# Rebalancing of the attention pipeline: projection jobs spaced one per head step, and a new split of the transposed-probability copies between the Scalar and Vector engines

A Trainium2 kernel in raw Bass, reviewed for correctness before it was run.

## The reference

~~~python
import numpy as np
import jax
import jax.numpy as jnp
def _softmax(x, axis=-1):
    return jax.nn.softmax(x, axis=axis)
def _gelu(x):
    return jax.nn.gelu(x, approximate=True)
def _silu(x):
    return jax.nn.silu(x)
def _sigmoid(x):
    return jax.nn.sigmoid(x)
def _layernorm(x, axis=-1, eps=1e-05):
    m = jnp.mean(x, axis=axis, keepdims=True)
    v = jnp.var(x, axis=axis, keepdims=True)
    return (x - m) / jnp.sqrt(v + eps)
def _scatter_add(tgt, idx, src, axis=0):
    return tgt.at[idx].add(src)
def _segment_sum(src, seg, n):
    return jax.ops.segment_sum(src, seg, n)
kernel_name = 'mk_adj_resnorm_d1_adj_r2_406f9f'
def setup_inputs(seed: int=0):
    np.random.seed(seed)
    _w = jnp.asarray
    def _rec_inputs():
        import jax
        import jax.numpy as jnp
        _gk = jax.random.key(seed)
        x = -0.0001538 + 1 * jax.random.normal(jax.random.fold_in(_gk, 1), (32, 256, 384), jnp.float32)
        _a = jax.random.bernoulli(jax.random.fold_in(_gk, 2), 0.0078125, (32, 256, 256))
        _af = _a.astype(jnp.float32)
        _af = _af * jax.random.uniform(jax.random.fold_in(_gk, 3), (32, 256, 256), jnp.float32, 0.05, 0.999992)
        adj = _af
        return (x, adj)
    x, adj = _rec_inputs()
    def _L0_gnn_setup():
        import jax, jax.numpy as jnp
        import numpy as np
        B, N, D, H = (8, 512, 384, 12)
        HD = D // H
        def _split_heads(x):
            b, n, _ = x.shape
            return x.reshape(b, n, H, HD).transpose(0, 2, 1, 3)
        key = jax.random.key(seed)
        ks = jax.random.split(key, 10)
        input_graph = jax.random.normal(ks[0], (B, N, D), dtype=jnp.float32)
        u = jax.random.uniform(ks[1], (B, N, N), dtype=jnp.float32)
        keep = jax.random.uniform(ks[2], (B, N, N)) < 0.15
        adj = jnp.where(keep, u, 0.0)
        s = 1.0 / np.sqrt(D)
        Wq = jax.random.normal(ks[3], (D, D), dtype=jnp.float32) * s
        bq = jnp.zeros((D,), dtype=jnp.float32)
        Wk = jax.random.normal(ks[4], (D, D), dtype=jnp.float32) * s
        bk = jnp.zeros((D,), dtype=jnp.float32)
        Wv = jax.random.normal(ks[5], (D, D), dtype=jnp.float32) * s
        bv = jnp.zeros((D,), dtype=jnp.float32)
        beta = jnp.asarray(0.1, dtype=jnp.float32)
        return {'input_graph': input_graph, 'adj': adj, 'Wq': Wq, 'bq': bq, 'Wk': Wk, 'bk': bk, 'Wv': Wv, 'bv': bv, 'beta': beta}
    _L0_gnn_all = _L0_gnn_setup()
    _L0_gnn_in = {k: v for k, v in _L0_gnn_all.items() if k in ('Wq', 'bq', 'Wk', 'bk', 'Wv', 'bv', 'beta')}
    del _L0_gnn_all
    return {'x': x, 'adj': adj, 'L0_gnn_Wq': _L0_gnn_in['Wq'], 'L0_gnn_bq': _L0_gnn_in['bq'], 'L0_gnn_Wk': _L0_gnn_in['Wk'], 'L0_gnn_bk': _L0_gnn_in['bk'], 'L0_gnn_Wv': _L0_gnn_in['Wv'], 'L0_gnn_bv': _L0_gnn_in['bv'], 'L0_gnn_beta': _L0_gnn_in['beta']}
def reference(x, adj, L0_gnn_Wq, L0_gnn_bq, L0_gnn_Wk, L0_gnn_bk, L0_gnn_Wv, L0_gnn_bv, L0_gnn_beta):
    import jax
    import jax.numpy as jnp
    def _L0_gnn_ref(input_graph, adj, Wq, bq, Wk, bk, Wv, bv, beta):
        import jax, jax.numpy as jnp
        import numpy as np
        B, N, D, H = (8, 512, 384, 12)
        HD = D // H
        def _split_heads(x):
            b, n, _ = x.shape
            return x.reshape(b, n, H, HD).transpose(0, 2, 1, 3)
        q = _split_heads(input_graph @ Wq + bq)
        k = _split_heads(input_graph @ Wk + bk)
        v = _split_heads(input_graph @ Wv + bv)
        scores = jnp.einsum('bhqd,bhkd->bhqk', q, k) / jnp.sqrt(jnp.asarray(HD, input_graph.dtype))
        adj_e = adj[:, None, :, :]
        scores = scores + beta * adj_e
        scores = jnp.where(adj_e > 0, scores, jnp.asarray(-9000000000000000.0, scores.dtype))
        probs = jax.nn.softmax(scores, axis=-1)
        out = jnp.einsum('bhqk,bhkd->bhqd', probs, v)
        return out.transpose(0, 2, 1, 3).reshape(input_graph.shape[0], input_graph.shape[1], D)
    x = _layernorm(x + _L0_gnn_ref(x, adj, L0_gnn_Wq, L0_gnn_bq, L0_gnn_Wk, L0_gnn_bk, L0_gnn_Wv, L0_gnn_bv, L0_gnn_beta), axis=-1)
    return x
_drawn_inputs = setup_inputs
def setup_inputs(seed=0):
    import zlib
    import numpy as np
    out = dict(_drawn_inputs(seed))
    spreads = {'L0_gnn_bq': (0.0, 0.322), 'L0_gnn_bk': (0.0, 0.8), 'L0_gnn_bv': (0.0, 0.1)}
    factors = {}
    for name, (base, spread) in spreads.items():
        noise = np.random.default_rng([zlib.crc32(name.encode()), seed]).standard_normal(out[name].shape)
        drawn = base * np.exp(spread * noise) if base else spread * noise
        out[name] = jnp.asarray(drawn.astype(out[name].dtype))
    for name, factor in factors.items():
        out[name] = (out[name] * factor).astype(out[name].dtype)
    return out
~~~

## The kernel before

This version passed the check below.

~~~python
from contextlib import ExitStack
import concourse.bass as bass
from concourse import mybir
F32 = mybir.dt.float32
F32R = mybir.dt.float32r
I32 = mybir.dt.int32
ALU = mybir.AluOpType
ACT = mybir.ActivationFunctionType
P = 128
PAIRED = ((0, 0), (0, 1), (1, 0))
PARTS = len(PAIRED)
MASKED = -9.0e15
BIG = 3.0e38
EPS = 1e-5
RSQRT_SEED = 0x5F3759DF
NEWTON = 3
DMA = 16
def graph_attention_program(nc, x, adj, wq, bq, wk, bk, wv, bv, beta, out):
    B, N, D = x.shape
    HD = 32
    H = D // HD
    T = N // P
    C = D // P
    G = D // P
    J = P // HD
    STEPS = H
    NS = 3
    AHEAD = NS
    NH = 3
    NT = 2
    NP = 8
    JOBS = 2 * G + T + C
    JOB_STEP = [max(k - 1, 0) for k in range(JOBS)]
    LOWS = 2 * G + C
    KV, KX = 2 * G, 2 * G + T
    EXPS = T * H
    PAIRS = B // 2
    x_v = x.rearrange("b (t p) d -> b p t d", p=P)
    adj_v = adj.rearrange("b (t p) k -> b p t k", p=P)
    out_v = out.rearrange("b (t p) d -> b p t d", p=P)
    ctx = ExitStack()
    with ctx:
        def sb(name, shape, dt=F32):
            return ctx.enter_context(nc.sbuf_tensor(name, shape, dt))
        def sem(name):
            return ctx.enter_context(nc.semaphore(name))
        w_raw = sb("w_raw", [P, 3, C, D])
        w_high = sb("w_high", [P, 3, C, D], F32R)
        w_low = sb("w_low", [P, 3, C, D], F32R)
        qk_bias = sb("qk_bias", [P, 2, G])
        bv_row = sb("bv_row", [P, D])
        beta_col = sb("beta_col", [P, 1])
        ident = sb("ident", [P, P])
        x_sb = sb("x_sb", [P, 2, T, D])
        adj_sb = sb("adj_sb", [P, 2, T, N])
        adj_beta = sb("adj_beta", [P, T, N])
        not_edge = sb("not_edge", [P, T, N])
        bias_sb = sb("bias_sb", [P, 2, T, N])
        x_res = sb("x_res", [P, 2, T, D])
        xt_high = sb("xt_high", [P, C, N], F32R)
        xt_low = sb("xt_low", [P, C, N], F32R)
        qk_parts = sb("qk_parts", [P, 4, G, N], F32R)
        stack = sb("stack", [P, 2, 2, J, G, N], F32R)
        v_sb = sb("v_sb", [P, 2, T, D])
        neg_scores = sb("neg_scores", [P, T * NH, N])
        neg_max = sb("neg_max", [P, 2, T, H])
        probs = sb("probs", [P, T * NH, N])
        row_sum = sb("row_sum", [P, 2, T, H])
        inv_sum = sb("inv_sum", [P, 2, T, H])
        probs_t = sb("probs_t", [P, NP, T, N])
        heads_t = sb("heads_t", [P, N])
        att = sb("att", [P, 2, T, D])
        y_sb = sb("y_sb", [P, T, D])
        stats = sb("stats", [P, T, 6])
        mean_var = sb("mean_var", [P, T, 2])
        var_eps = sb("var_eps", [P, T])
        half_bits = sb("half_bits", [P, T], I32)
        rstd = sb("rstd", [P, T])
        nt_a = sb("nt_a", [P, T])
        nt_b = sb("nt_b", [P, T])
        nt_c = sb("nt_c", [P, T])
        shift = sb("shift", [P, T])
        o_sb = sb("o_sb", [P, 2, T, D])
        def bank(name):
            return ctx.enter_context(nc.psum_tensor(name, [P, 512], F32))
        s_bank = [bank(f"s_bank{n}") for n in range(NS)]
        t_bank = [bank(f"t_bank{n}") for n in range(NT)]
        o_bank = bank("o_bank")
        j_bank = [bank(f"j_bank{n}") for n in range(2)]
        w_in = [sem(f"w_in{n}") for n in range(3)]
        small_in = sem("small_in")
        x_in = [sem(f"x_in{n}") for n in range(2)]
        adj_in = [sem(f"adj_in{n}") for n in range(2)]
        stacked = [sem(f"stacked{j}") for j in range(J)]
        out_done = [sem(f"out_done{n}") for n in range(2)]
        ident_zero = sem("ident_zero")
        ident_ready = sem("ident_ready")
        w_scaled = sem("w_scaled")
        w_high_ready = sem("w_high_ready")
        w_low_ready = sem("w_low_ready")
        scores_ready = sem("scores_ready")
        turned = sem("turned")
        group_ready = sem("group_ready")
        group_turned = sem("group_turned")
        job_ready = sem("job_ready")
        max_ready = sem("max_ready")
        probs_t_v = sem("probs_t_v")
        probs_t_a = sem("probs_t_a")
        low_ready = sem("low_ready")
        high_ready = sem("high_ready")
        exp_ready = sem("exp_ready")
        heads_t_ready = sem("heads_t_ready")
        inv_ready = sem("inv_ready")
        att_ready = sem("att_ready")
        not_edge_ready = sem("not_edge_ready")
        stats_ready = sem("stats_ready")
        moments_ready = sem("moments_ready")
        half_ready = sem("half_ready")
        adj_beta_ready = sem("adj_beta_ready")
        bias_ready = sem("bias_ready")
        res_ready = sem("res_ready")
        y_ready = sem("y_ready")
        var_ready = sem("var_ready")
        chain = sem("chain")
        normed = sem("normed")
        passed_v, passed_p, passed_s = sem("passed_v"), sem("passed_p"), sem("passed_s")
        CHAIN = 4 * NEWTON + 2
        def count(i, par, each, more):
            return i * (2 * each) + (par * each + more)
        def wait(eng, s, value):
            if not (isinstance(value, int) and value <= 0):
                eng.wait_ge(s, value)
        def take_wait(eng, s):
            eng.sem_inc(s, 1)
        def job_count(i, par, k):
            return count(i, par, JOBS, C + k + 1)
        def low_count(i, par, k):
            done = k + 1 if k < KV else KV if k < KX else k + 1 - T
            return count(i, par, LOWS, C + done)
        def walk(eng, batch):
            batch(0, 0)
            batch(0, 1)
            with eng.Fori(1, PAIRS - 1) as i:
                batch(i, 0)
                batch(i, 1)
            batch(PAIRS - 1, 0)
            batch(PAIRS - 1, 1)
        def jobs_at(h):
            return range(JOB_STEP.index(h), JOB_STEP.index(h) + JOB_STEP.count(h)) if h in JOB_STEP else ()
        def is_last(i, par):
            return isinstance(i, int) and i == PAIRS - 1 and par == 1
        def is_tail(i):
            return isinstance(i, int) and i == PAIRS - 1
        def by_scalar(h):
            return h % J == 3
        def copied(n):
            if n < 0:
                v, a = copied(n + H)
                return v - copied(H)[0], a - copied(H)[1]
            a = sum(by_scalar(h) for h in range(n))
            return n - a, a
        def copy_slot_free(eng, i, par, h):
            done = (par * H + h - NP) // J + 1 - par * G
            wait(eng, group_ready, count(i, par, G, done))
        block = ctx.enter_context(nc.Block())
        @block.sync
        def _(sp):
            def load_w(n):
                sp.dma_start(w_raw[:, n, :, :], (wq, wk, wv)[n].rearrange("(c p) n -> p c n", p=P)).then_inc(w_in[n], DMA)
            def held(value):
                return value if isinstance(value, int) else sp.snap(value)
            def load_x(i, par):
                sp.dma_start(x_sb[:, par, :, :], x_v[2 * i + par]).then_inc(x_in[par], DMA)
            def load_adj(i, par):
                sp.dma_start(adj_sb[:, par, :, :], adj_v[2 * i + par]).then_inc(adj_in[par], DMA)
            load_x(0, 0)
            load_w(0)
            with nc.allow_non_contiguous_dma("a few small biases"):
                for n, b in enumerate((bq, bk)):
                    sp.dma_start(qk_bias[:, n, :], b.rearrange("(g p) -> p g", p=P)).then_inc(small_in, DMA)
                sp.dma_start(bv_row[:, :], bv.rearrange("(a d) -> a d", a=1).to_broadcast([P, D])).then_inc(small_in, DMA)
                sp.dma_start(beta_col[:, :], beta.to_broadcast([P, 1])).then_inc(small_in, DMA)
            load_w(1)
            load_adj(0, 0)
            load_w(2)
            load_x(0, 1)
            load_adj(0, 1)
            def stack_parts(i, par):
                multiplied = held(count(i, par, STEPS, -STEPS))
                wait(sp, low_ready, low_count(i, par, KV - 1))
                take_wait(sp, passed_s)
                wait(sp, scores_ready, multiplied)
                for j in range(J):
                    for n, (q_part, k_part) in enumerate(PAIRED):
                        src = qk_parts[HD * j:HD * (j + 1), q_part:2 + k_part + 1:2 + k_part - q_part, :, :]
                        sp.dma_start(stack[HD * n:HD * (n + 1), par, :, j, :, :].bitcast(F32),
                                     src.bitcast(F32)).then_inc(stacked[j], DMA)
            def store(i, par):
                wait(sp, normed, count(i, par, T, T))
                sp.dma_start(out_v[2 * i + par], o_sb[:, par, :, :]).then_inc(out_done[par], DMA)
            stack_parts(0, 0)
            def batch(i, par):
                first = isinstance(i, int) and i == 0
                jobs, batches = held(job_count(i, par, -1)), held(count(i, par, 1, 1))
                if not is_tail(i):
                    wait(sp, job_ready, jobs)
                    take_wait(sp, passed_s)
                    wait(sp, res_ready, batches)
                    load_x(i + 1, par)
                    wait(sp, bias_ready, batches)
                    load_adj(i + 1, par)
                if not is_last(i, par):
                    stack_parts(i + par, 1 - par)
                if not first:
                    store(i - 1, par)
            walk(sp, batch)
            store(PAIRS - 1, 0)
            store(PAIRS - 1, 1)
            sp.wait_ge(out_done[0], DMA * PAIRS)
            sp.wait_ge(out_done[1], DMA * PAIRS)
        @block.tensor
        def _(pe):
            def turn_x(i, par, c, k, jobs_before):
                if c == 0:
                    wait(pe, x_in[par], (i + 1) * DMA)
                b = j_bank[k % 2]
                for t in range(T):
                    mm = pe.transpose(b[:, t * P:(t + 1) * P], x_sb[:, par, t, c * P:(c + 1) * P], ident[:, :])
                mm.then_inc(job_ready, 1)
            def free_bank(high, low):
                wait(pe, high_ready, high)
                wait(pe, low_ready, low)
            def project(i, par, k, ahead=True):
                b = j_bank[(C + par * JOBS + k) % 2]
                if k >= 2:
                    free_bank(job_count(i, par, k - 2), low_count(i, par, k - 2))
                else:
                    free_bank(count(i, par, JOBS, C + k - 1), count(i, par, LOWS, C + k - 1))
                if k == 0:
                    wait(pe, low_ready, count(i, par, LOWS, C))
                if k < KV:
                    q, g = k // G, k % G
                    pairs = [(wp[:, q, c, g * P:(g + 1) * P], xp[:, c, :])
                             for wp, xp in ((w_high, xt_high), (w_high, xt_low), (w_low, xt_high)) for c in range(C)]
                    n = N
                elif k < KX:
                    t = k - KV
                    pairs = [(xp[:, c, t * P:(t + 1) * P], wp[:, 2, c, :])
                             for wp, xp in ((w_high, xt_high), (w_high, xt_low), (w_low, xt_high)) for c in range(C)]
                    n = D
                else:
                    turn_x(i + par, 1 - par, k - KX, C + par * JOBS + k, None)
                    return
                for m, (w, a) in enumerate(pairs):
                    mm = pe.matmul(b[:, 0:n], w, a, start=(m == 0), stop=(m == len(pairs) - 1))
                mm.then_inc(job_ready, 1)
            def scores(i, par, h):
                g, j = h // J, h % J
                if g == 0:
                    wait(pe, stacked[j], count(i, par, PARTS * DMA, PARTS * DMA))
                wait(pe, max_ready, count(i, par, EXPS, T * (h - NS + 1)))
                b = s_bank[h % NS]
                R = PARTS * HD
                for t in range(T):
                    mm = pe.matmul(b[:, t * N:(t + 1) * N], stack[0:R, par, 0, j, g, t * P:(t + 1) * P],
                                   stack[0:R, par, 1, j, g, :], start=True, stop=True)
                mm.then_inc(scores_ready, 1)
            def turn(i, par, h):
                wait(pe, exp_ready, count(i, par, EXPS, T * (h + 1)))
                done_v, done_a = copied(h - NT + 1)
                wait(pe, probs_t_v, count(i, par, copied(H)[0], done_v))
                wait(pe, probs_t_a, count(i, par, copied(H)[1], done_a))
                b = t_bank[h % NT]
                for t in range(T):
                    for k in range(T):
                        mm = pe.transpose(b[:, k * N + t * P:k * N + (t + 1) * P],
                                          probs[:, (T * h + t) % (T * NH), k * P:(k + 1) * P], ident[:, :])
                mm.then_inc(turned, 1)
            def values(i, par, g):
                wait(pe, probs_t_v, count(i, par, copied(H)[0], copied(J * (g + 1))[0]))
                wait(pe, probs_t_a, count(i, par, copied(H)[1], copied(J * (g + 1))[1]))
                if g == 0:
                    wait(pe, high_ready, job_count(i, par, KX - 1))
                wait(pe, att_ready, count(i, par, G, g))
                for k in range(T):
                    for j in range(J):
                        h = J * g + j
                        mm = pe.matmul(o_bank[HD * j:HD * (j + 1), 0:N], v_sb[:, par, k, h * HD:(h + 1) * HD],
                                       probs_t[:, (par * H + h) % NP, k, :], start=(k == 0), stop=(k == T - 1))
                mm.then_inc(group_ready, 1)
            def turn_group(i, par, g):
                wait(pe, heads_t_ready, count(i, par, G, g + 1))
                for t in range(T):
                    mm = pe.transpose(o_bank[:, N + t * P:N + (t + 1) * P], heads_t[:, t * P:(t + 1) * P], ident[:, :])
                mm.then_inc(group_turned, 1)
            pe.wait_ge(ident_ready, 1)
            for c in range(C):
                if c >= 2:
                    free_bank(c - 1, c - 1)
                turn_x(0, 0, c, c, None)
            for k in range(JOBS):
                if k in (0, G, KV):
                    pe.wait_ge(w_low_ready, 1 + (0, G, KV).index(k))
                project(0, 0, k)
            for h in range(AHEAD):
                scores(0, 0, h)
            def batch(i, par):
                for h in range(H):
                    if h + AHEAD < H:
                        scores(i, par, h + AHEAD)
                    elif not is_last(i, par):
                        scores(i + par, 1 - par, h + AHEAD - H)
                    turn(i, par, h)
                    if h % J == 2:
                        if h > J:
                            values(i, par, h // J - 1)
                        elif not (isinstance(i, int) and i == 0 and par == 0):
                            values(i - 1 + par, 1 - par, G - 1)
                    if h % J == 0 and not (isinstance(i, int) and i == 0 and par == 0 and h <= J):
                        if h > J:
                            turn_group(i, par, h // J - 2)
                        else:
                            turn_group(i - 1 + par, 1 - par, G - 2 + h // J)
                    for k in jobs_at(h):
                        if not is_last(i, par) and (k < KX or not is_tail(i)):
                            project(i + par, 1 - par, k)
            walk(pe, batch)
            turn_group(PAIRS - 1, 1, G - 2)
            values(PAIRS - 1, 1, G - 1)
            turn_group(PAIRS - 1, 1, G - 1)
        @block.scalar
        def _(act):
            def exps(i, par, h):
                for t in range(T):
                    wait(act, max_ready, count(i, par, EXPS, T * h + t + 1))
                    if t == 0:
                        wait(act, turned, count(i, par, STEPS, h - NH + 1))
                    slot = (T * h + t) % (T * NH)
                    nc.scalar.activation(probs[:, slot, :], neg_scores[:, slot, :], ACT.Exp,
                                         bias=neg_max[:, par, t, h:h + 1], scale=-1.0,
                                         accum_out=row_sum[:, par, t, h:h + 1]).then_inc(exp_ready, 1)
            def high(i, par, k):
                wait(act, job_ready, job_count(i, par, k))
                b = j_bank[(C + par * JOBS + k) % 2]
                if k < KV:
                    q, g = k // G, k % G
                    if k == 0:
                        for j in range(J):
                            wait(act, stacked[j], count(i, par, PARTS * DMA, 0))
                    ins = nc.scalar.activation(qk_parts[:, 2 * q, g, :], b[:, 0:N], ACT.Identity, bias=qk_bias[:, q, g:g + 1])
                elif k < KX:
                    t = k - KV
                    wait(act, group_ready, count(i, par, G, -G))
                    ins = nc.scalar.activation(v_sb[:, par, t, :], b[:, 0:D], ACT.Identity)
                else:
                    ins = nc.scalar.activation(xt_high[:, k - KX, :], b[:, 0:N], ACT.Identity)
                ins.then_inc(high_ready, 1)
            def copy_turned(i, par, h):
                wait(act, turned, count(i, par, STEPS, h + 1))
                copy_slot_free(act, i, par, h)
                nc.scalar.activation(probs_t[:, (par * H + h) % NP, :, :], t_bank[h % NT][:, :].rearrange(
                    "p (k q) -> p k q", k=T), ACT.Identity).then_inc(probs_t_a, 1)
            def copy_group(i, par, g):
                wait(act, group_ready, count(i, par, G, g + 1))
                wait(act, group_turned, count(i, par, G, g))
                nc.scalar.activation(heads_t[:, :], o_bank[:, 0:N], ACT.Identity).then_inc(heads_t_ready, 1)
            for c in range(C):
                act.wait_ge(job_ready, c + 1)
                nc.scalar.activation(xt_high[:, c, :], j_bank[c % 2][:, 0:N], ACT.Identity).then_inc(high_ready, 1)
            for n in range(3):
                if n == 0:
                    act.wait_ge(w_scaled, 2)
                else:
                    act.wait_ge(w_in[n], DMA)
                nc.scalar.activation(w_high[:, n, :, :], w_raw[:, n, :, :], ACT.Identity).then_inc(w_high_ready, 1)
            for k in range(JOBS):
                high(0, 0, k)
            exps(0, 0, 0)
            def batch(i, par):
                start = isinstance(i, int) and i == 0 and par == 0
                for h in range(H):
                    if h + 1 < H:
                        exps(i, par, h + 1)
                    elif not is_last(i, par):
                        exps(i + par, 1 - par, 0)
                    if h >= 1 and by_scalar(h - 1):
                        copy_turned(i, par, h - 1)
                    if h == 0 and by_scalar(H - 1) and not start:
                        copy_turned(i - 1 + par, 1 - par, H - 1)
                    if h % J == 3:
                        if h > J:
                            copy_group(i, par, h // J - 1)
                        elif not start:
                            copy_group(i - 1 + par, 1 - par, G - 1)
                    for k in jobs_at(h - 1):
                        if not is_last(i, par) and (k < KX or not is_tail(i)):
                            high(i + par, 1 - par, k)
            walk(act, batch)
            copy_turned(PAIRS - 1, 1, H - 1)
            copy_group(PAIRS - 1, 1, G - 1)
        @block.vector
        def _(dve):
            def maxima(i, par, h):
                wait(dve, scores_ready, count(i, par, STEPS, h + 1))
                if h == 0:
                    wait(dve, bias_ready, count(i, par, 1, 1))
                for t in range(T):
                    wait(dve, exp_ready, count(i, par, EXPS, T * (h - NH) + t + 1))
                    take_wait(dve, passed_v)
                    nc.vector.tensor_tensor_reduce(
                        neg_scores[:, (T * h + t) % (T * NH), :], s_bank[h % NS][:, t * N:(t + 1) * N], bias_sb[:, par, t, :],
                        -1.0, BIG, ALU.add, ALU.min, neg_max[:, par, t, h:h + 1]).then_inc(max_ready, 1)
            def low(i, par, k):
                wait(dve, high_ready, job_count(i, par, k))
                b = j_bank[(C + par * JOBS + k) % 2]
                if k < KV:
                    q, g = k // G, k % G
                    ins = nc.vector.scalar_tensor_tensor(qk_parts[:, 2 * q + 1, g, :], b[:, 0:N], qk_bias[:, q, g:g + 1],
                                                         qk_parts[:, 2 * q, g, :].bitcast(F32), ALU.add, ALU.subtract)
                else:
                    ins = nc.vector.tensor_tensor(xt_low[:, k - KX, :], b[:, 0:N],
                                                  xt_high[:, k - KX, :].bitcast(F32), ALU.subtract)
                ins.then_inc(low_ready, 1)
            def copy_turned(i, par, h):
                wait(dve, turned, count(i, par, STEPS, h + 1))
                copy_slot_free(dve, i, par, h)
                nc.vector.tensor_copy(probs_t[:, (par * H + h) % NP, :, :], t_bank[h % NT][:, :].rearrange(
                    "p (k q) -> p k q", k=T)).then_inc(probs_t_v, 1)
            def invert(i, par, g):
                wait(dve, exp_ready, count(i, par, EXPS, T * J * (g + 1)))
                nc.vector.reciprocal(inv_sum[:, par, :, J * g:J * (g + 1)],
                                     row_sum[:, par, :, J * g:J * (g + 1)]).then_inc(inv_ready, 1)
            def divide(i, par, g):
                wait(dve, group_turned, count(i, par, G, g + 1))
                wait(dve, inv_ready, count(i, par, G, g + 1))
                if g == 0:
                    wait(dve, y_ready, count(i, par, 1, -1))
                nc.vector.tensor_tensor(
                    att[:, par, :, g * P:(g + 1) * P].rearrange("p t (j d) -> p t j d", j=J),
                    o_bank[:, N:2 * N].rearrange("p (t j d) -> p t j d", t=T, j=J),
                    inv_sum[:, par, :, J * g:J * (g + 1)].unsqueeze(3).to_broadcast([P, T, J, HD]),
                    ALU.mult).then_inc(att_ready, 1)
            def edges(i, par):
                wait(dve, adj_in[par], (i + 1) * DMA)
                wait(dve, bias_ready, count(i, par, 1, 0))
                nc.vector.tensor_scalar(not_edge[:, :, :], adj_sb[:, par, :, :], 0.0, MASKED,
                                        ALU.is_le, ALU.mult).then_inc(not_edge_ready, 1)
            def moments(i, par, t):
                if t == 0:
                    wait(dve, y_ready, count(i, par, 1, 1))
                nc.vector.bn_stats(stats[:, t, :], y_sb[:, t, :]).then_inc(stats_ready, 1)
            def gather_moments(i, par):
                wait(dve, normed, count(i, par, T, 0))
                for t in range(T):
                    dve.wait_ge(stats_ready, count(i, par, T, t + 1))
                    take_wait(dve, passed_v)
                    nc.vector.bn_aggr(mean_var[:, t, :], stats[:, t, :]).then_inc(moments_ready, 1)
            def seed(i, par):
                dve.wait_ge(var_ready, count(i, par, 1, 1))
                nc.vector.tensor_scalar(half_bits[:, :], var_eps[:, :].bitcast(I32), 1, None,
                                        ALU.logical_shift_right).then_inc(half_ready, 1)
            dve.wait_ge(w_in[0], DMA)
            dve.wait_ge(small_in, 4 * DMA)
            scale = float(HD) ** -0.5
            nc.vector.tensor_scalar(w_raw[:, 0, :, :], w_raw[:, 0, :, :], scale, None, ALU.mult).then_inc(w_scaled, 1)
            nc.vector.tensor_scalar(qk_bias[:, 0, :], qk_bias[:, 0, :], scale, None, ALU.mult).then_inc(w_scaled, 1)
            for c in range(C):
                dve.wait_ge(high_ready, c + 1)
                nc.vector.tensor_tensor(xt_low[:, c, :], j_bank[c % 2][:, 0:N], xt_high[:, c, :].bitcast(F32),
                                        ALU.subtract).then_inc(low_ready, 1)
            def weights_low(n):
                dve.wait_ge(w_high_ready, n + 1)
                nc.vector.tensor_tensor(w_low[:, n, :, :], w_raw[:, n, :, :], w_high[:, n, :, :].bitcast(F32),
                                        ALU.subtract).then_inc(w_low_ready, 1)
            weights_low(0)
            weights_low(1)
            for k in range(JOBS):
                if k == G:
                    weights_low(2)
                if k == KV:
                    edges(0, 0)
                if not KV <= k < KX:
                    low(0, 0, k)
            for h in range(2):
                maxima(0, 0, h)
            def batch(i, par):
                start = isinstance(i, int) and i == 0 and par == 0
                before, other = i - 1 + par, 1 - par
                for h in range(H):
                    if h + 2 < H:
                        maxima(i, par, h + 2)
                    elif not is_last(i, par):
                        maxima(i + par, other, h + 2 - H)
                    if h == 0 and not start and not by_scalar(H - 1):
                        copy_turned(before, other, H - 1)
                    if h >= 1 and not by_scalar(h - 1):
                        copy_turned(i, par, h - 1)
                    for k in jobs_at(h - 1):
                        if not is_last(i, par) and (k < KV or (k >= KX and not is_tail(i))):
                            low(i + par, other, k)
                    if h == 1 and not is_last(i, par):
                        edges(i + par, other)
                    if h % J == 3:
                        if h > J:
                            invert(i, par, h // J - 1)
                        elif not start:
                            invert(before, other, G - 1)
                    if h == 1 and not start:
                        divide(before, other, G - 2)
                    if h == J + 1 and not start:
                        divide(before, other, G - 1)
                    if h > J + 1 and h % J == 1:
                        divide(i, par, h // J - 2)
                    if h in (J + 3, J + 4) and not start:
                        moments(before, other, h - J - 3)
                    if h == J + 5 and not start:
                        gather_moments(before, other)
                    if h == J + 7 and not start:
                        seed(before, other)
            walk(dve, batch)
            if not by_scalar(H - 1):
                copy_turned(PAIRS - 1, 1, H - 1)
            divide(PAIRS - 1, 1, G - 2)
            invert(PAIRS - 1, 1, G - 1)
            divide(PAIRS - 1, 1, G - 1)
            for t in range(T):
                moments(PAIRS - 1, 1, t)
            gather_moments(PAIRS - 1, 1)
            seed(PAIRS - 1, 1)
        @block.gpsimd
        def _(pool):
            nc.gpsimd.memset(ident[:, :], 0.0).then_inc(ident_zero, 1)
            pool.wait_ge(ident_zero, 1)
            nc.gpsimd.affine_select(out=ident[:, :], in_=ident[:, :], compare_op=ALU.not_equal, fill=1.0, base=0,
                                    pattern=[[-1, P]], channel_multiplier=1).then_inc(ident_ready, 1)
            pool.wait_ge(small_in, 4 * DMA)
            def bias(i, par):
                wait(pool, adj_in[par], (i + 1) * DMA)
                wait(pool, bias_ready, count(i, par, 1, 0))
                take_wait(pool, passed_p)
                nc.gpsimd.tensor_scalar(adj_beta[:, :, :], adj_sb[:, par, :, :], 0.0, beta_col[:, 0:1],
                                        ALU.max, ALU.mult).then_inc(adj_beta_ready, 1)
                pool.wait_ge(adj_beta_ready, count(i, par, 1, 1))
                pool.wait_ge(not_edge_ready, count(i, par, 1, 1))
                wait(pool, max_ready, count(i, par, EXPS, -EXPS))
                nc.gpsimd.tensor_tensor(bias_sb[:, par, :, :], adj_beta[:, :, :], not_edge[:, :, :],
                                        ALU.add).then_inc(bias_ready, 1)
            def residual(i, par):
                wait(pool, x_in[par], (i + 1) * DMA)
                wait(pool, y_ready, count(i, par, 1, -1))
                nc.gpsimd.tensor_tensor(x_res[:, par, :, :], x_sb[:, par, :, :],
                                        bv_row[:, :].unsqueeze(1).to_broadcast([P, T, D]), ALU.add).then_inc(res_ready, 1)
            def add_residual(i, par):
                wait(pool, att_ready, count(i, par, G, G))
                pool.wait_ge(res_ready, count(i, par, 1, 1))
                wait(pool, normed, count(i, par, T, 0))
                nc.gpsimd.tensor_tensor(y_sb[:, :, :], att[:, par, :, :], x_res[:, par, :, :], ALU.add).then_inc(y_ready, 1)
            def layer_norm(i, par):
                step = [0]
                def link(ins):
                    step[0] += 1
                    ins.then_inc(chain, 1)
                    pool.wait_ge(chain, count(i, par, CHAIN, step[0]))
                    take_wait(pool, passed_p)
                wait(pool, moments_ready, count(i, par, T, T))
                take_wait(pool, passed_p)
                nc.gpsimd.tensor_scalar(var_eps[:, :], mean_var[:, :, 1], 1.0, EPS, ALU.mult, ALU.add).then_inc(var_ready, 1)
                pool.wait_ge(var_ready, count(i, par, 1, 1))
                pool.wait_ge(half_ready, count(i, par, 1, 1))
                take_wait(pool, passed_p)
                link(nc.gpsimd.tensor_scalar(rstd[:, :].bitcast(I32), half_bits[:, :], -1.0, float(RSQRT_SEED),
                                             ALU.mult, ALU.add))
                for _ in range(NEWTON):
                    link(nc.gpsimd.tensor_tensor(nt_a[:, :], rstd[:, :], rstd[:, :], ALU.mult))
                    link(nc.gpsimd.tensor_tensor(nt_b[:, :], nt_a[:, :], var_eps[:, :], ALU.mult))
                    link(nc.gpsimd.tensor_scalar(nt_c[:, :], nt_b[:, :], -0.5, 1.5, ALU.mult, ALU.add))
                    link(nc.gpsimd.tensor_tensor(rstd[:, :], rstd[:, :], nt_c[:, :], ALU.mult))
                link(nc.gpsimd.tensor_tensor(shift[:, :], mean_var[:, :, 0], rstd[:, :], ALU.mult))
                assert step[0] == CHAIN
                wait(pool, out_done[par], i * DMA)
                take_wait(pool, passed_p)
                for t in range(T):
                    nc.gpsimd.tensor_scalar(o_sb[:, par, t, :], y_sb[:, t, :], rstd[:, t:t + 1], shift[:, t:t + 1],
                                            ALU.mult, ALU.subtract).then_inc(normed, 1)
            bias(0, 0)
            residual(0, 0)
            def batch(i, par):
                start = isinstance(i, int) and i == 0 and par == 0
                if not is_last(i, par):
                    bias(i + par, 1 - par)
                if not start:
                    add_residual(i - 1 + par, 1 - par)
                if not is_last(i, par):
                    residual(i + par, 1 - par)
                if not start:
                    layer_norm(i - 1 + par, 1 - par)
            walk(pool, batch)
            add_residual(PAIRS - 1, 1)
            layer_norm(PAIRS - 1, 1)
_INS = ["x", "adj", "L0_gnn_Wq", "L0_gnn_bq", "L0_gnn_Wk", "L0_gnn_bk", "L0_gnn_Wv", "L0_gnn_bv", "L0_gnn_beta"]
def kernel(**inputs):
    import numpy as _np
    import concourse.bacc as _bacc
    from concourse import mybir as _mybir
    from concourse.bass_utils import run_bass_kernel_spmd as _run
    nc = _bacc.Bacc("TRN2", target_bir_lowering=False, num_devices=1)
    arrays, args = {}, []
    for name in _INS:
        a = _np.ascontiguousarray(inputs[name])
        if a.ndim == 0 or name.endswith("beta"):
            a = a.reshape(1, 1)
        arrays[f"in_{name}_dram"] = a
        args.append(nc.dram_tensor(f"in_{name}_dram", a.shape, _mybir.dt.from_np(a.dtype), kind="ExternalInput").ap())
    shape = inputs["x"].shape
    args.append(nc.dram_tensor("out_0_dram", shape, _mybir.dt.float32, kind="ExternalOutput").ap())
    graph_attention_program(nc, *args)
    r = _run(nc, [arrays], core_ids=[0])
    return r.results[0]["out_0_dram"]
~~~

## The change

The change spreads the eleven projection and transpose jobs for the next batch evenly, one per head step, instead of putting two into the first step. It also moves more of the PSUM-to-SBUF copies of the transposed probabilities to the Scalar engine: heads 1, 4, 7 and 10 instead of 3, 7 and 11. The Vector engine, which carries the row maxima and the low-part residuals, then has eight copies per batch instead of nine. All semaphore targets derive from `by_scalar` through `copied`, so the counts should follow the new split.

~~~diff
--- before.py
+++ after.py
@@ -29,9 +29,9 @@
     NH = 3
     NT = 2
     NP = 8
     JOBS = 2 * G + T + C
-    JOB_STEP = [max(k - 1, 0) for k in range(JOBS)]
+    JOB_STEP = list(range(JOBS))
     LOWS = 2 * G + C
     KV, KX = 2 * G, 2 * G + T
     EXPS = T * H
     PAIRS = B // 2
@@ -151,9 +151,9 @@
             return isinstance(i, int) and i == PAIRS - 1 and par == 1
         def is_tail(i):
             return isinstance(i, int) and i == PAIRS - 1
         def by_scalar(h):
-            return h % J == 3
+            return h % 3 == 1
         def copied(n):
             if n < 0:
                 v, a = copied(n + H)
                 return v - copied(H)[0], a - copied(H)[1]
~~~

## The check

The check is the build for the chip, then a run in the instruction-level simulator with its race detector on. The run must end, and the outputs must be finite and agree with the reference within bounds. The ways it can end:

A. it passes
B. a data race: two accesses to the same memory (SBUF, PSUM or DRAM) that nothing orders, a PSUM bank conflict among them
C. a semaphore race: a wait that different increments can meet, or an increment or clear that is not ordered with a wait and can change what the wait sees
D. deadlock or hang: instructions wait on each other for ever, whether the build finds the cycle, the simulator stops, or the run times out
E. NaN or inf turns up in an output or on the way
F. wrong values: finite, but they differ from the reference by more than the check allows
G. a read of memory that was never written or still holds another tile's data, or an access out of bounds
H. the build refuses the kernel: no space, an operand or instruction that the hardware rules do not allow, or a check of the builder such as low-precision accumulation
I. the chip stops the program with an error

## The review, before the run

The shapes give T=2, C=3, G=3, J=4, H=12, JOBS=11, KV=6, KX=8, PAIRS=16.

**Job schedule.** `JOB_STEP` is now 0..10.
- The Tensor engine issues job k at step k. Scalar and Vector handle it at step k+1 through `jobs_at(h - 1)`. Job 10 lands at step 11, still inside the batch, and `jobs_at(-1)` is empty.
- Job k waits for `high` and `low` of job k-2, which sit in step k-1 of the other two engines. Those steps need nothing from Tensor steps k or later.
- Job 0 of the next batch needs all C low parts of x. The last is `low(10)` at Vector step 11, after `high(10)` at Scalar step 11, after job 10 at Tensor step 10. There is no cycle.
- `stack_parts` now waits for `low(5)` at Vector step 6. The first reader, `scores` of the next batch's head 0, is at Tensor step 9. Safe.
- `turn_x` moves later, so its x load has more time. `xt_high` is rewritten only after `job_ready` for job 8 or later, by when the in-order Tensor queue has finished jobs 0–7. Safe.
- `v_sb`: jobs 6 and 7 wait for the previous batch's `values`, whose last group is at Tensor step 2. Safe.
- `j_bank`: `low` waits for `high`, and the Tensor engine waits for both. Lows are 9 per batch, since V jobs have none, and `low_count` matches. Safe.

**Copy split inside the batches.**
- Scalar takes heads 1, 4, 7, 10. Vector takes 0, 2, 3, 5, 6, 8, 9, 11. `copied(4)`=(3,1), `copied(8)`=(5,3), `copied(12)`=(8,4).
- `copied(-1)` = (7,4)-(8,4) = (-1,0), so `turn` of head 0 waits for everything but the previous head 11. That frees the right `t_bank`.
- `copy_slot_free` depends only on head and slot. The previous occupant's `values` is issued at least two steps earlier. Safe.
- Head 11 now belongs to Vector. At step 0 of the following batch Vector runs `if h == 0 and not start and not by_scalar(H - 1)`, and Scalar skips its twin line because `by_scalar(11)` is false (11 % 3 = 2). Exactly one engine copies it there.

**The tail: least trust.** After the walk, Vector runs `if not by_scalar(H - 1): copy_turned(PAIRS - 1, 1, H - 1)`. That guard is now true.

Scalar, after its own walk, runs `copy_turned(PAIRS - 1, 1, H - 1)` with no guard. This was right while `by_scalar(11)` held (11 % 4 = 3). Now both engines copy head 11 of the last batch.

Both copies wait for the same values: `turned` >= 15*24+12+12 = 384 and `group_ready` >= 15*6+3+1 = 94. Both read `t_bank[1]` and both write `probs_t` slot (12+11)%8 = 7. No semaphore stands between them.
- This is an unordered write against write in SBUF.
- It is also a Scalar read against a Vector read of one PSUM bank over all partitions. The Trainium skill's PSUM page counts read-against-read as a collision.

The consumer does not cover the extra copy either. `values(PAIRS - 1, 1, G - 1)` waits for `probs_t_v` >= 31*8+8 = 256 and `probs_t_a` >= 31*4+4 = 128. Scalar reaches 128 with head 10, and the stray copy is increment 129. The matmuls may read slot 7 while Scalar is rewriting it.

In-order execution on Scalar does not help. `copy_group` comes after the stray copy, but neither Vector nor `values` waits for that copy.

**Values and termination.** Both copies would write the same numbers, so a value comparison alone could pass. No wait is short of increments, so the run should end. The race detector is what should object.

**Other.** The o_bank hand-offs, softmax sums, residual, layer norm and stores are untouched. There are no new shapes, dtypes or allocations, and nothing unwritten is read.

Chances: A 4%, B 90%, C 2%, D 2%, E 0%, F 1%, G 0%, H 0%, I 1%.

Forecast: B.

## The result

The version failed with a data race.

~~~text
PsumBankConflict: PSUM bank conflict (core 0): DVE READ(t_bank1) and the earlier Activation READ(t_bank1) both use PSUM bank 4, partitions 0-31, and nothing orders them: the earlier instruction is Activation instruction #1347 and engine DVE is only synchronized with Activation instructions through #1344. Two engines may not access one 2048-byte PSUM bank within the same 32-partition quadrant at the same time, reads included and whether or not their bytes overlap (here partitions 0-127 on Activation and 0-127 on DVE): the bank is one single-ported RAM per partition and the hardware does not arbitrate. On trn2 the NEFF runs to completion and NRT reports TRAINIUM_NC_ERROR_TYPE_PSUM_COLLISION (NRT_EXEC_COMPLETED_WITH_ERR, code 1004), a colliding read can return corrupted data and a colliding Activation or DVE write is mostly dropped; measured for every pairing of a PE write, an Activation read or write and a DVE read or write in one block, clean across quadrants and across banks. Order the two with a semaphore wait, or put them on different banks. (neuron-cc's scheduler fences such pairs, in a pass concourse does not run; Tile serializes the accesses to each PSUM bank.)
Prior Instruction I-3003 : ACT Activation wait:S[group_ready]>=94 out=[dt.float32@probs_t_set+3584:[[4096, 128], [1, 512]]] in=[dt.float32@t_bank1_set:[[512, 128], [1, 512]], 0, 1, 0] func=ActivationFunctionType.Identity  update:S[probs_t_a]++1
Current Instruction I-4198 : DVE TensorCopy wait:S[group_ready]>=94 out=[dt.float32@probs_t_set+3584:[[4096, 128], [1, 512]]] in=[dt.float32@t_bank1_set:[[512, 128], [1, 512]]]  update:S[probs_t_v]++1
~~~

## The repair

A later version passed the same check. Against the failing version:

~~~diff
--- before.py
+++ after.py
@@ -396,7 +396,8 @@
                         if not is_last(i, par) and (k < KX or not is_tail(i)):
                             high(i + par, 1 - par, k)
             walk(act, batch)
-            copy_turned(PAIRS - 1, 1, H - 1)
+            if by_scalar(H - 1):
+                copy_turned(PAIRS - 1, 1, H - 1)
             copy_group(PAIRS - 1, 1, G - 1)
         @block.vector
         def _(dve):
~~~

## Why

**The fault.** The change makes `by_scalar(h)` return `h % 3 == 1` in place of `h % J == 3`. Head 11 therefore moves from the Scalar engine to the Vector engine: 11 % 4 = 3 was true, while 11 % 3 = 2 makes the new test false.

Inside the batches every copy follows `by_scalar`. After `walk`, the last head of the last batch gets a copy of its own on each engine.
- The Vector side is guarded: `if not by_scalar(H - 1):` before `copy_turned(PAIRS - 1, 1, H - 1)`.
- The Scalar side is not: `copy_turned(PAIRS - 1, 1, H - 1)` stands alone after `walk(act, batch)`.

While head 11 belonged to Scalar, the missing guard made no difference. Now the Vector guard is true and the Scalar call still runs, so head 11 of the last batch is copied twice.

**How the message arises.** Both copies have i = 15, par = 1, h = 11.
- The source is `t_bank[11 % 2]`, which is `t_bank1`. Three `s_bank` tensors and `t_bank0` come before it, which agrees with bank 4.
- The destination is slot (12 + 11) % 8 = 7 of `probs_t`. A slot has T*N = 512 elements, and 7 * 512 = 3584, the offset printed for both instructions.
- `copy_slot_free` gives done = (12 + 11 - 8) // 4 + 1 - 3 = 1, so the wait is 15*6 + 3 + 1 = 94. That is the `group_ready` value printed on both.
- The other wait of both is `turned` >= 15*24 + 12 + 12 = 384.

For this copy both engines wait for the same Tensor engine events, and neither waits for the other's copy. The message says so: Vector is synchronised with Activation only through #1344, and the other read is #1347. Two engines reading one bank on the same partitions with no order between them is the reported conflict.

The same pair also writes slot 7 twice without an order. `values(PAIRS - 1, 1, G - 1)` does not cover the extra write either. It waits for `probs_t_a` >= 31*4 + 4 = 128, which head 10 meets, so the surplus copy is increment 129. The message printed names only the bank conflict; these two follow from the code.

**The repair.** It adds `if by_scalar(H - 1):` before the Scalar call. The two tails are now complementary, as the two step-0 cases in `batch` already were, so one engine copies head 11. This is a cure, since the second access no longer exists:
- For this head, `t_bank1` has one reader and slot 7 has one writer.
- `probs_t_a` ends at 32*4 = 128.
- `probs_t_v` reaches 32*8 = 256 with the Vector copy, and `values` waits for exactly that.

The repair has no other line. The new `JOB_STEP = list(range(JOBS))` and the new `by_scalar` rule both stay, and that version passes. The job spacing therefore has nothing to do with the failure, and the new split passes the check once both tails follow it.

**Not settled.** The run shows that the order is missing. It does not show whether the two reads would overlap in time, or whether any output value would have changed.

## On a chip

It could do harm: the Trainium skill's PSUM page states that a Scalar read and a Vector read of one bank and quadrant at the same time raise `PSUM_COLLISION`, that the run ends with status 1004, and that the readers mostly get wrong data. Whether these two copies coincide on a chip was not run; they wait for the same semaphore values. Wrong values would enter through head 11 of the last batch, and the layer norm would spread them over each affected row of that batch.

## The review in hindsight

The forecast was right, and so was the place. The deciding step was to evaluate the predicate at the boundary head, "11 % 3 = 2", and then to read both tails against it: the Vector guard became true while Scalar "runs `copy_turned(PAIRS - 1, 1, H - 1)` with no guard". Working out 384, 94, `t_bank[1]` and slot 7 for both copies showed that they share their waits and order nothing between themselves. The message prints the 94, the bank and the slot offset.

One remark needs a limit: "Both copies would write the same numbers, so a value comparison alone could pass". It assumes that both reads return the bank's contents. The skill page on PSUM, which the review itself cites for read against read, says that colliding readers mostly get wrong data, so on a chip the two copies need not agree.

## What to carry to other kernels

When a predicate decides which engine does a piece of work, evaluate it at the first and last index before and after the change, and check every prologue and epilogue copy of that work for a guard. An unguarded call that happened to agree with the old predicate can become a second, unordered copy under the new one. Semaphore targets derived from the predicate do not reveal this, because a surplus increment leaves no `wait_ge` short of its target. Two engines that only read one PSUM bank and quadrant still need an order between them.
